# A change to a kernel

A Trainium2 kernel in raw Bass. Each change is traced through the code before it is run; then its result is given, and at the end why.

## The inputs

From the reference program:

~~~python
kernel_name = 'mk_gnn_preln_d4_gnn_r32_3c4fb7'
~~~

The reference program's inputs, by name, type and shape:

~~~text
x: float32 [3125, 64]
src: int32 [100000]
dst: int32 [100000]
edge_attr_3: float32 [100000, 3]
edge_weight: float32 [100000]
L0_gnn_W1p: float32 [128, 64]
L0_gnn_b1p: float32 [128]
L0_gnn_W1n: float32 [128, 64]
L0_gnn_b1n: float32 [128]
L0_gnn_W2p: float32 [64, 128]
L0_gnn_b2p: float32 [64]
L0_gnn_W2n: float32 [64, 128]
L0_gnn_b2n: float32 [64]
L2_gnn_W: float32 [64, 64]
L2_gnn_b: float32 [64]
L3_gnn_Wd1: float32 [3, 64]
L3_gnn_bd1: float32 [64]
L3_gnn_g1: float32 [64]
L3_gnn_b1: float32 [64]
L3_gnn_Wd2: float32 [64, 64]
L3_gnn_bd2: float32 [64]
L3_gnn_g2: float32 [64]
L3_gnn_b2: float32 [64]
L3_gnn_W1: float32 [64, 64]
L3_gnn_W2: float32 [64, 64]
L3_gnn_W3: float32 [64, 64]
~~~

## The kernel

This version passes the check below. Parts that the changes do not touch are left out, as marked.

~~~python
import concourse.bass as bass
from concourse import mybir
from contextlib import ExitStack
N_NODES, D = 3125, 64
NP, NT = 125, 25
N_EDGES = 100000
GROUP, CPG = 512, 4
BATCH = 2 * GROUP
NB = -(-N_EDGES // BATCH)
NB += NB % 2
EP = NB * BATCH
HALF = EP // 2
EC = EP // 128
TURNS = NB // 2
FREE = 2
BIG = 1.0e30
# ... lines 17 to 22 left out
POS = {0: 0, 1: 1, 5: 2, 6: 3, 2: 0, 3: 1, 4: 2}
KIND = {0: 0, 1: 0, 5: 0, 6: 0, 2: 1, 3: 1, 4: 1}
EPS = 1e-5
def gnn_kernel(nc, x, src_seq, src_half, src_cols, dst_cols, dst_pad, dst_prev, w_seq, w_rows, attr, W1pT, b1p, W1nT, b1n,
# ... lines 27 to 30 left out
    with ExitStack() as ctx:
        def sb(name, shape, dt=f32):
            return ctx.enter_context(nc.sbuf_tensor(name, shape, dt))
        def sem(name):
            return ctx.enter_context(nc.semaphore(name))
# ... lines 36 to 38 left out
        T128A = dram("table128a", (N_NODES, 128))
        T64 = dram("table64", (N_NODES, D))
        W1T = dram("w1_table", (N_NODES, D))
# ... lines 42 to 53 left out
        xs = sb("xs", [128, NT, D])
        h = sb("h", [128, NT, D])
        acc = sb("acc", [128, NT, D])
        sq = sb("sq", [128, NT, D])
        tab = sb("tab", [128, NT, 128])
# ... lines 59 to 63 left out
        dinv2 = sb("dinv2", [128, NT, 2])
        dinv1 = sb("dinv1", [128, NT])
        endn = sb("endn", [128, NT])
        nt_a = sb("nt_a", [128, NT])
# ... lines 68 to 70 left out
        sd = sb("sd", [128, NT])
        degs = sb("degs", [128, NT, 2])
        sdegs = sb("sdegs", [128, NT, 3])
        gates = sb("gates", [128, NT])
        end_i = sb("end_i", [128, NT], i32)
# ... lines 76 to 83 left out
        b2d = sb("b2d", [128, D])
# ... lines 85 to 106 left out
        Z = sb("Z", [128, NT * NCOL // 4])
        R_COLS = 2 * 8 * 128 * 2 + 2 * BATCH + 10 * GROUP
# ... lines 109 to 146 left out
        attr_t = carve(GROUP)[0:6, :]
        yc, sqd = ([carve(GROUP), carve(GROUP)] for _ in range(2))
        lnv, rsd, yn, d1, d2 = (carve(GROUP) for _ in range(5))
# ... lines 150 to 176 left out
        dT = carve(2 * GROUP).rearrange("p (h e) -> p h e", h=2)
        hold, lg, dm, lm, rr, ee, ev = (carve(GROUP) for _ in range(7))
        nbig = carve(2 * GROUP).rearrange("p (h e) -> p h e", h=2)
        mx = carve(2 * (GROUP + 1)).rearrange("p (h e) -> p h e", h=2)
        ss = carve(2 * GROUP).rearrange("p (h e) -> p h e", h=2)
        nn = carve(2 * GROUP).rearrange("p (h e) -> p h e", h=2)
        midw = carve(128)
        rows192 = Z[:, 0:NT * 192]
        arow = sb("arow", [128, 192])
# ... lines 186 to 203 left out
        deg_ready = sem("deg_ready")
        deg_sd = sem("deg_sd")
        dwprep = sem("dwprep")
        dwdma = sem("dwdma")
# ... lines 208 to 214 stand in the diff
        mid_r = sem("mid_r")
        mid_t = sem("mid_t")
        arow_r = sem("arow_r")
        fin_ready = sem("fin_ready")
        fin_w = sem("fin_w")
        z_ready = sem("z_ready")
        z_tr = sem("z_tr")
        z_sb = sem("z_sb")
# ... lines 223 to 225 left out
        mm_read = sem("mm_read")
        chain = sem("chain")
        keep_in = [[sem(f"keep_in_{k}{i}") for i in range(2)] for k in ("main", "general")]
        idx_in = [[sem(f"idx_in_{k}{i}") for i in range(2)] for k in ("main", "general")]
# ... lines 230 to 244 left out
        carry0 = [sem(f"carry0_{k}") for k in ("main", "general")]
        weighted = sem("weighted")
        transposed = [sem(f"transposed_{k}") for k in ("main", "general")]
        scanned = [sem(f"scanned_{k}") for k in ("main", "general")]
        back = [sem(f"back_{k}") for k in ("main", "general")]
        evac = [sem(f"evac_{k}") for k in ("main", "general")]
        out_done = [[sem(f"out_done_{k}{i}") for i in range(2)] for k in ("main", "general")]
# ... lines 252 to 264 left out
        l_ready = sem("l_ready")
# ... lines 266 to 271 left out
        ev_ready = sem("ev_ready")
        sums_ready = sem("sums_ready")
        def ready(b):
            return b + 1 + FREE
        def freed(b):
            return b + 1
        WIDTH = [128, 128, D, D, D, D, 128]
        TABLE = [T128, T128, T64, T64, T64, T64, T128]
        STATES = [S128, S128, S64, S64, S64, S64, S192]
        N_LOADS = 34
        def seq_rows(S, w):
            return S[0:EP, :].rearrange("(i u p c) w -> i p u (c w)", u=2, p=128, c=CPG)
        half_rows = S192[0:EP, :].rearrange("(u i p c) w -> i p u (c w)", u=2, p=128, c=CPG)
        starts_rows = STARTS[0:EP, :].rearrange("(u i p c) w -> u i p c w", u=2, p=128, c=CPG)
# ... lines 286 to 293 stand in the diff
            if p not in (1, 5):
                return [(None, None)] * 2
            T = n + (TURNS if p == 5 else 0)
            turns_before = 2 if p == 5 or not isinstance(n, int) else n
# ... lines 298 to 307 left out
            return PS[0:NP, (4, 6, 5)[k // 2], (k % 2) * 256:(k % 2) * 256 + NT * WIN]
        def t_slot(p, s):
            return PS[:, 0:2, :] if p < 2 else PS[:, 2 * s:2 * s + 2, :]
        def u_slot(p, s):
# ... lines 312 to 317 stand in the diff
        def round_slot(r, g):
            return banks(2 * ((NG * r + g) % 4), 2).rearrange("p (t w) -> p t w", t=4)
        block = ctx.enter_context(nc.Block())
        @block.sync
        def _(sp):
# ... lines 323 to 332 left out
            load(xs[0:NP], x.rearrange("(t p) d -> p t d", p=NP))
# ... lines 334 to 339 left out
            load(bias1[:], b1p.unsqueeze(1))
            load(bias1n[:], b1n.unsqueeze(1))
# ... lines 342 to 349 left out
            for u in range(2):
                q = slice(64 * u, 64 * u + 64)
                load(Wd2b[q, q], Wd2)
                load(bdc[q, 0:1], bd1.unsqueeze(1))
                load(bdc[q, 1:2], bd2.unsqueeze(1))
                load(gcol[q, 0:1], g1.unsqueeze(1))
                load(gcol[q, 1:2], g2.unsqueeze(1))
            load(midn[:], dst_pad[HALF:HALF + 1].partition_broadcast(128))
            for u in range(2):
                q = slice(64 * u, 64 * u + 64)
                sp.dma_start(bcol[q, 0:1], b1.unsqueeze(1)).then_inc(dwdma, 16)
                sp.dma_start(bcol[q, 1:2], b2.unsqueeze(1)).then_inc(dwdma, 16)
# ... lines 362 to 378 left out
            sp.wait_ge(dwprep, 1)
            sp.dma_start(WC, Wd1r[:]).then_inc(dwdma, 16)
            sp.wait_ge(dwdma, 96)
            sp.dma_start(Wd1b[0:3, 0:64], WC).then_inc(dwdma, 16)
# ... lines 383 to 393 stand in the diff
                def batch_loads(n, s, first):
                    b = n * 2 + s
                    if not first:
                        sp.wait_ge(gathered[p][s], n * 128)
                        sp.nop(nofuse=True)
                    sp.dma_start(idx[:, s, :], table[bass.ds(b, 1)].rearrange("o p k -> (o p) k")).then_inc(idx_in[kd][s], 16)
                    if p < 6:
                        sp.wait_ge(scanned[kd], freed(b0 + b))
                        sp.nop(nofuse=True)
                        sp.dma_start(keep[:, s, :], KEEP[bass.ds(b * BATCH, BATCH)].partition_broadcast(128)
                                     ).then_inc(keep_in[kd][s], 16)
                    else:
                        sp.wait_ge(transposed[kd], freed(b0 + b))
                        sp.nop(nofuse=True)
                        for u in range(2):
                            sp.dma_start(Dw[:, s, :, u, :],
                                         starts_rows[u][bass.ds(b, 1)].rearrange("o p c w -> (o p) c w")
                                         ).then_inc(l3_in[s], 16)
                        sp.dma_start(dT[:, s, :], DENC[:, bass.ds(b * GROUP, GROUP)]).then_inc(l3_in[s], 16)
                        sp.wait_ge(m_ready, freed(b))
                        sp.nop(nofuse=True)
                        for u in range(2):
                            sp.dma_start(keep[64 * u:64 * u + 64, s, 0:GROUP],
                                         KEEP[bass.ds(b * GROUP + u * HALF, GROUP)].partition_broadcast(64)
                                         ).then_inc(keep_in[kd][s], 16)
                    if p in (1, 5) and s == 0:
# ... lines 420 to 423 left out
                        for u in range(2):
                            sp.dma_start(attr_t[3 * u:3 * u + 3, :],
                                         attr[u][:, bass.ds(j * GROUP, GROUP)]).then_inc(attr_in, 16)
# ... lines 427 to 435 left out
                for p in (2, 3, 4):
                    pass_loads(p)
            pass_loads(5)
            pass_loads(6)
# ... lines 440 to 448 stand in the diff
            nc.gpsimd.iota(nid_i[:], pattern=[[NP, NT]], base=0, channel_multiplier=1).then_inc(consts, 1)
            pool.wait_ge(consts, 2)
            nc.gpsimd.affine_select(out=ident[:], in_=ident[:], compare_op=ALU.not_equal, fill=1.0, base=0,
                                    pattern=[[-1, 128]], channel_multiplier=1).then_inc(consts, 1)
# ... lines 453 to 455 left out
            for t in range(NT):
                nc.gpsimd.indirect_dma_start(blkrows[0:NP, t, :], None, blocks,
                                             bass.IndirectOffsetOnAxis(blk_i[0:NP, t:t + 1], 0)).then_inc(blk_rows, 16)
            pool.wait_ge(last_ready, 1)
            pool.wait_ge(q_w, 16)
            for t in range(NT):
                nc.gpsimd.indirect_dma_start(q4n[0:NP, t, :], None, Q4,
                                             bass.IndirectOffsetOnAxis(last_i[0:NP, t:t + 1], 0)).then_inc(q_rows, 16)
# ... lines 464 to 470 stand in the diff
                        nc.gpsimd.indirect_dma_start(STARTS, bass.IndirectOffsetOnAxis(start_i[0:NP, t:t + 1], 0),
                                                     acc[0:NP, t, :], None).then_inc(starts_w, 16)
                    nc.gpsimd.indirect_dma_start(midw[:, 64:128], None, W1T,
                                                 bass.IndirectOffsetOnAxis(midn[:], 0)).then_inc(mid_r, 16)
                pool.nop(nofuse=True)
                with pool.Fori(0, TURNS) as n:
                    for s in range(2):
                        pool.wait_ge(idx_in[kd][s], n * 16 + 16 * (TURNS * pos + 1))
                        pool.nop(nofuse=True)
                        pool.wait_ge(transposed[kd], n * 2 + freed(NB * pos + s))
                        pool.nop(nofuse=True)
                        for k in range(8):
                            to = (k % CPG) * 2 + k // CPG if p == 6 else k
                            table = T128A if p == 6 and k < CPG else TABLE[p]
                            nc.gpsimd.indirect_dma_start(ring[:, s, to, 0:w], None, table,
                                                         bass.IndirectOffsetOnAxis(idx[:, s, k:k + 1], 0)
                                                         ).then_inc(gathered[p][s], 16)
                for s in range(2):
                    pool.wait_ge(out_done[kd][s], 16 * (TURNS * (pos + 1) + 1))
                if p == 0:
                    pool.wait_ge(zeroed, 16 * 16)
# ... lines 492 to 501 stand in the diff
            with pool.If(pool.value_load(flag[0:1, 0:1], min_val=0, max_val=1) != 0):
                for p in (2, 3, 4):
                    pass_gathers(p)
# ... lines 505 to 507 left out
        def _(pe):
# ... lines 509 to 521 left out
            def forward(p, b, s, gather_count):
                w, kd = WIDTH[p], KIND[p]
# ... lines 524 to 526 left out
                pe.wait_ge(scanned[kd], ready(b - 1) if p < 2 else freed(b))
# ... lines 528 to 533 left out
                last.then_inc(transposed[kd], 1)
            def backward(p, b, s):
                w, kd = WIDTH[p], KIND[p]
                pe.wait_ge(scanned[kd], ready(b))
                pe.wait_ge(evac[kd], ready(b - 1) if p < 2 else freed(b))
                pe.nop(nofuse=True)
                for k in range(8):
                    u, c = k // CPG, k % CPG
                    i = SC[0:w, s, u * GROUP:(u + 1) * GROUP].rearrange("p (q c) -> p q c", c=CPG)[:, :, c]
                    last = nc.tensor.transpose(u_slot(p, s)[:, k * w:(k + 1) * w], i, ident[0:w, 0:w])
                last.then_inc(back[kd], 1)
# ... lines 545 to 564 left out
            def encode_q(layer, j):
                pe.wait_ge(sq_ready[layer], j + 1)
                before = (1, j - 1) if layer == 0 else (0, j + 2)
                if layer == 1 and isinstance(j, int) and j == NB - 1:
                    before = (1, j)
                if not (isinstance(before[1], int) and before[1] < 1):
# ... lines 571 to 579 stand in the diff
                                                   ident[0:NP, 0:NP])
                    last.then_inc(z_tr, 1)
                turn(0)
                for g, (t0, m) in enumerate(groups):
                    G0 = NG * k + g
                    if g + 1 < NG:
                        turn(g + 1)
                    pe.wait_ge(z_sb, G0 + 1)
                    lhs = zT[:, G0 % 2, :]
                    if k == 0:
                        if g >= 2:
                            pe.wait_ge(h1_sb, g - 1)
                        nc.tensor.matmul(PS[:, 2 + g % 2, 0:m * NP], Wcat[:], zT[:, G0 % 2, 0:m * NP],
                                         start=True, stop=True).then_inc(h1_mm, 1)
                        pe.wait_ge(h1_sb, g + 1)
                        lhs = h1T[:, G0 % 2, :]
                    if G0 >= 2:
                        pe.wait_ge(mm_read, G0 - 1)
                    ow = rhs.shape[-1]
                    for t in range(m):
                        bank, col = (4 + 2 * (G0 % 2) + t // 2, (t % 2) * ow)
# ... lines 601 to 603 left out
            def edge_pass(p):
                b0 = NB * POS[p]
                def turn(n):
                    for s, (P, Q) in enumerate(encoder_parts(p, n)):
# ... lines 608 to 610 left out
                        if Q:
                            encode_q(*Q)
# ... lines 613 to 619 left out
            project(0, 128, rows_of(0), W2cat[:])
# ... lines 621 to 624 left out
            general = pe.value_load(flag[0:1, 0:1], min_val=0, max_val=1)
            with pe.If(general == 0):
                for r in range(3):
                    for g, (t0, m) in enumerate(groups):
                        if NG * r + g >= 4:
                            pe.wait_ge(r_read, NG * r + g - 3)
                        for t in range(m):
                            targets = slice((t0 + t) * NP, (t0 + t) * NP + 128)
                            for q in range(NT):
                                if g == 0 and t == 0 and q % 4 == 0:
                                    pe.wait_ge(split, NG * r + q // 4 + 1)
# ... lines 636 to 638 left out
            with pe.If(general != 0):
# ... lines 640 to 642 left out
            for P, Q in encoder_tail:
                if P:
                    encode_p(*P)
                if Q:
                    encode_q(*Q)
            project(1, D, h, LWT[:])
            project(2, D, h, W123[:])
            b0 = NB * POS[6]
            pe.wait_ge(mid_r, 16)
            nc.tensor.matmul(PS[:, 7, 0:1], midw, ident[:, 0:1], start=True, stop=True).then_inc(mid_t, 1)
            def forward6(b, i, s, turn):
                pe.wait_ge(l3_in[s], turn * 48 + 48)
                pe.wait_ge(l_ready, i + 1)
# ... lines 656 to 659 left out
                pe.wait_ge(ev_ready, i + 1)
# ... lines 661 to 667 left out
                for u, part in ((0, slice(0, 64)), (1, slice(192, 256))):
                    for c in range(CPG):
                        cols = PS[64 * u:64 * u + 64, 2 + s, :].rearrange("p (q c) -> p q c", c=CPG)[:, :, c]
                        last = nc.tensor.matmul(cols, Gs[:, c, part], ident[:], start=False, stop=(c == CPG - 1),
                                                skip_group_check=True)
                last.then_inc(transposed[0], 1)
            def backward6(b, s):
                pe.wait_ge(sums_ready, b + 1 - b0)
                pe.wait_ge(evac[0], ready(b - 1))
                for q, t in enumerate((mx[:, s, 1:GROUP + 1], ss[:, s, :], nn[:, s, :])):
# ... lines 678 to 691 left out
        def _(act):
# ... lines 693 to 696 left out
            std(1, var[0:NP], sd[0:NP], ln_var, ln_sd, eps[0:NP])
            def store(p, b, s, turn):
                w, kd = WIDTH[p], KIND[p]
                act.wait_ge(back[kd], ready(b))
                act.wait_ge(out_done[kd][s], turn * 16 + 16 * (TURNS * POS[p] + 1))
                o = O[:, s * 1024:s * 1024 + 8 * w]
                nc.scalar.copy(o, u_slot(p, s)[:, 0:8 * w]).then_inc(evac[kd], 1)
                act.wait_ge(evac[kd], ready(b))
                dst = seq_rows(STATES[p], w)[bass.ds(turn * 2 + s, 1)].rearrange("o p u e -> (o p) u e")
                act.dma_start(dst, o.rearrange("p (u e) -> p u e", u=2)).then_inc(out_done[kd][s], 16)
# ... lines 707 to 709 left out
            def encode_q1(layer, j):
# ... lines 711 to 713 left out
                nc.scalar.activation(rsd, lnv, ACT.Exp, scale=-0.5).then_inc(sd_ready[layer], 1)
            def encode_q2(layer, j):
# ... lines 716 to 720 left out
                if layer == 1:
                    act.wait_ge(gelu_ready[1], j + 1)
                    act.dma_start(DENC[:, bass.ds(j * GROUP, GROUP)], d2).then_inc(d_w, 16)
            def take(k, zw):
                for g, (t0, m) in enumerate(groups):
                    G0 = NG * k + g
                    act.wait_ge(z_tr, G0 + 1)
                    if G0 >= 2:
                        act.wait_ge(mm_done, G0 - 1)
                    nc.scalar.copy(zT[0:zw, G0 % 2, 0:m * NP], PS[0:zw, G0 % 2, 0:m * NP]).then_inc(z_sb, 1)
                    if k == 0:
                        act.wait_ge(h1_mm, g + 1)
                        nc.scalar.activation(h1T[:, G0 % 2, 0:m * NP], PS[:, 2 + g % 2, 0:m * NP], ACT.Relu,
# ... lines 734 to 741 left out
            def edge_pass(p):
                b0 = NB * POS[p]
                def turn(n):
                    for s, (P, Q) in enumerate(encoder_parts(p, n)):
                        if Q:
                            encode_q1(*Q)
                        if P:
                            encode_p(*P)
                        if Q:
                            encode_q2(*Q)
# ... lines 752 to 765 left out
            std(2, var[0:NP], sd[0:NP], ln_var, ln_sd, eps[0:NP])
            act.wait_ge(flag_ready, 1)
            general = act.value_load(flag[0:1, 0:1], min_val=0, max_val=1)
            with act.If(general != 0):
                for p in (2, 3, 4):
                    edge_pass(p)
            std(3, var[0:NP], sd[0:NP], ln_var, ln_sd, eps[0:NP])
            edge_pass(5)
            for P, Q in encoder_tail:
                if P:
                    encode_p(*P)
                if Q:
                    encode_q1(*Q)
                    encode_q2(*Q)
            take(1, D)
            std(4, var[0:NP], sd[0:NP], ln_var, ln_sd, eps[0:NP])
            take(2, D)
            b0 = NB * POS[6]
            def reset_term(turn, s):
                act.wait_ge(keep_in[0][s], turn * 32 + (16 * TURNS * POS[6] + 32))
                nc.scalar.activation(nbig[:, s, :], keep[:, s, 0:GROUP], ACT.Identity,
                                     bias=bigcol[:], scale=BIG).then_inc(nbig_ready, 1)
            def exps(i):
                act.wait_ge(dm_ready, i + 1)
                nc.scalar.activation(rr, dm, ACT.Exp).then_inc(exp_ready, 1)
                act.wait_ge(lm_ready, i + 1)
                nc.scalar.activation(ee, lm, ACT.Exp).then_inc(exp_ready, 1)
            def store6(b, i, s, turn):
                act.wait_ge(back[0], ready(b))
                act.wait_ge(out_done[0][s], turn * 16 + 16 * (TURNS * POS[6] + 1))
# ... lines 796 to 800 left out
                act.dma_start(half_rows[bass.ds(i, 1)].rearrange("o p u e -> (o p) u e"),
# ... lines 802 to 808 left out
                reset_term(n + 1, 0)
                exps(n * 2 + 2)
                store6(n * 2 + (b0 + 1), n * 2 + 1, 1, n)
                reset_term(n + 1, 1)
# ... lines 813 to 821 stand in the diff
        @block.vector
        def _(dve):
            v = nc.vector
            steps = [0]
            def link(ins):
                steps[0] += 1
                ins.then_inc(chain, 1)
                dve.wait_ge(chain, steps[0])
            TT, TS, STT = v.tensor_tensor, v.tensor_scalar, v.scalar_tensor_tensor
# ... lines 831 to 836 left out
            v.memset(bigcol[:], -BIG)
# ... lines 838 to 852 left out
            link(TS(wq[:, :, 1], wq[:, :, 0], -1.0, 0.0, ALU.mult, ALU.max))
            link(TS(wq[:, :, 0], wq[:, :, 0], 0.0, None, ALU.max))
# ... lines 855 to 857 left out
            TS(wpn[:, 0, :], wr, 0.0, None, ALU.max)
            link(TS(wpn[:, 1, :], wr, -1.0, 0.0, ALU.mult, ALU.max))
            for q in range(3):
                link(v.tensor_tensor_scan(sc[:, q, :], keepf, wpn[:, q, :], 0.0, ALU.mult, ALU.add))
            link(v.tensor_reduce(kmin[:], keepf, AX.X, ALU.min))
            link(v.tensor_copy(T3[:], sc[:, :, EC - 1]))
            link(TS(K3[:], T3[:], 0.0, kmin[:], ALU.mult, ALU.add))
# ... lines 865 to 876 left out
            for t in range(NT):
                link(TS(junk[0:NP, :], blast[0:NP, :], nid[0:NP, t:t + 1], None, ALU.is_le, ALU.add,
                        accum_out=nt_a[0:NP, t:t + 1]))
            v.tensor_copy(blk_i[0:NP], nt_a[0:NP]).then_inc(blk_ready, 1)
            dve.wait_ge(blk_rows, 16 * NT)
            blkf = tab[0:NP]
            link(TT(blkf, blkrows[0:NP], bc(nid[0:NP], 128), ALU.is_le))
            link(v.tensor_reduce(nt_b[0:NP], blkf, AX.X, ALU.add))
            link(STT(endn[0:NP], nt_a[0:NP], 128.0, nt_b[0:NP], ALU.mult, ALU.add))
            link(TS(nt_a[0:NP], endn[0:NP], -1.0, 0.0, ALU.add, ALU.max))
            v.tensor_copy(last_i[0:NP], nt_a[0:NP]).then_inc(last_ready, 1)
            dve.wait_ge(q_rows, 16 * NT)
            link(TT(valid[0:NP], q4n[0:NP, :, 3], nid[0:NP], ALU.is_equal))
            link(TT(q4n[0:NP, :, 0:3], q4n[0:NP, :, 0:3], bc(valid[0:NP], 3), ALU.mult))
            link(v.tensor_copy(cnt[0:NP], q4n[0:NP, :, 2]))
            link(TS(nt_b[0:NP], endn[0:NP], -1.0 - EP, None, ALU.add))
            link(TT(nt_b[0:NP], nt_b[0:NP], valid[0:NP], ALU.mult))
            link(TS(nt_b[0:NP], nt_b[0:NP], float(EP), None, ALU.add))
            link(v.tensor_copy(end_i[0:NP], nt_b[0:NP]))
            link(TS(nt_a[0:NP], nid[0:NP], float(EP), None, ALU.add))
            link(TT(nt_b[0:NP], endn[0:NP], cnt[0:NP], ALU.subtract))
            link(TT(nt_b[0:NP], nt_b[0:NP], nt_a[0:NP], ALU.subtract))
            link(TT(nt_b[0:NP], nt_b[0:NP], valid[0:NP], ALU.mult))
            link(TT(nt_b[0:NP], nt_b[0:NP], nt_a[0:NP], ALU.add))
            link(v.tensor_copy(start_i[0:NP], nt_b[0:NP]))
            link(TS(q4n[0:NP, :, 0:2], q4n[0:NP, :, 0:2], 1.0, None, ALU.add))
            link(TS(degs[0:NP], q4n[0:NP, :, 0:2], 0.0, None, ALU.is_gt))
# ... lines 904 to 906 left out
            link(v.reciprocal(sdegs[0:NP], sdegs[0:NP]))
            link(TT(dinv2[0:NP], sdegs[0:NP, :, 0:2], degs[0:NP], ALU.mult))
            link(TT(dinv1[0:NP], sdegs[0:NP, :, 2], valid[0:NP], ALU.mult))
            link(TS(dinv1s[0:NP], dinv1[0:NP], COUNT_SCALE, None, ALU.mult))
            dve.wait_ge(dwdma, 80)
            link(v.tensor_copy(midn_f[:], midl[:]))
            link(TS(gates[0:NP], nid[0:NP], midn_f[0:NP], None, ALU.is_equal))
            link(TS(nt_a[0:NP], endn[0:NP], float(HALF), None, ALU.is_gt))
            link(TT(gates[0:NP], gates[0:NP], nt_a[0:NP], ALU.mult))
            TS(Wcat[64:128, :], Wcat[64:128, :], -1.0, None, ALU.mult)
            TS(nident[:], ident[:], -1.0, None, ALU.mult)
            TT(bias1[:], bias1[:], bias1n[:], ALU.subtract)
            link(TT(b2d[:], b2bc[:, 0, :], b2bc[:, 1, :], ALU.subtract))
            link(v.tensor_reduce(wm[0:3], Wd1r[:], AX.X, ALU.add))
            link(TS(wm[0:3], wm[0:3], 1.0 / D, None, ALU.mult))
            TS(Wd1r[:], Wd1r[:], wm[0:3], None, ALU.subtract).then_inc(dwprep, 1)
            dve.wait_ge(dwprep, 1)
            for u in range(2):
                q = slice(64 * u, 64 * u + 64)
                link(v.tensor_reduce(wm[q], Wd2b[q, q], AX.X, ALU.add))
                link(TS(wm[q], wm[q], 1.0 / D, None, ALU.mult))
                link(TS(Wd2b[q, q], Wd2b[q, q], wm[q], None, ALU.subtract))
            TT(Cm[:], ident[:], Vm[:], ALU.subtract).then_inc(dwprep, 1)
            dve.wait_ge(dwpe, 1)
            v.tensor_copy(bdcc[:], PS[:, 4, 0:2]).then_inc(dwprep, 1)
            def layernorm(k):
                X, Hn, Sq = xs[0:NP], h[0:NP], sq[0:NP]
                link(v.tensor_reduce(mean[0:NP], X, AX.X, ALU.add))
                link(TS(mean[0:NP], mean[0:NP], 1.0 / D, None, ALU.mult))
                link(TT(Hn, X, bc(mean[0:NP], D), ALU.subtract))
                link(TT(Sq, Hn, Hn, ALU.mult))
                link(v.tensor_reduce(var[0:NP], Sq, AX.X, ALU.add))
# ... lines 939 to 951 stand in the diff
            link(v.tensor_copy(dstf, dst_ci))
            link(TS(tpart, srcf, -float(NP // 2), 1.0 / NP, ALU.add, ALU.mult))
            link(TS(tpart, tpart, ROUND, None, ALU.add))
            link(TS(tpart, tpart, -ROUND, None, ALU.add))
            link(STT(srow[:], tpart, -float(NP), srcf, ALU.mult, ALU.add))
            link(v.tensor_copy(base_bc, banks(6, 2)[:, 0:EC]))
            link(TT(dstf, dstf, base_bc, ALU.subtract))
            link(STT(qcol[:], tpart, float(WIN), dstf, ALU.mult, ALU.add))
            link(TT(scr[0:1, :], brow[0:1, :], base_bc[0:1, :], ALU.subtract))
            link(v.tensor_reduce(span[:], scr[0:1, :], AX.X, ALU.max))
            TS(span[:], span[:], float(WIN - 1), None, ALU.is_gt).then_inc(cnt_prep, 1)
            v.engine_nop().then_inc(scanned[0], FREE)
            v.engine_nop().then_inc(scanned[1], FREE)
            v.engine_nop().then_inc(back[0], FREE)
            v.engine_nop().then_inc(back[1], FREE)
            v.engine_nop().then_inc(evac[0], FREE)
            v.engine_nop().then_inc(evac[1], FREE)
            v.engine_nop().then_inc(transposed[0], FREE)
            v.engine_nop().then_inc(transposed[1], FREE)
            v.engine_nop().then_inc(m_ready, FREE)
            v.engine_nop().then_inc(counted, FREE)
            v.engine_nop().then_inc(inited, 1)
            def hot_rows(p, c):
                for k in range(CPB[p]):
                    TS(hot_p[:, k, :], cols200[:, 0:NP], srow[:, bass.ds(c + k, 1)], None, ALU.is_equal)
                    last = TS(hot_q[:, k, :], cols200[:], qcol[:, bass.ds(c + k, 1)], None, ALU.is_equal)
                last.then_inc(hot, 1)
            def add_counts(p, b, c, firsts):
                dve.wait_ge(paired, b + 1)
                for k in range(CPB[p]):
                    window = cnt8[0:NP, :, bass.ds(firsts[k], WIN)]
                    dve.wait_ge(counted, ready(c + (k - 1)))
                    TT(window, window, count_slot(k).rearrange("p (t j) -> p t j", j=WIN), ALU.add).then_inc(counted, 1)
            def edge_pass(p):
                w, kd = WIDTH[p], KIND[p]
                b0 = NB * POS[p]
                v.memset(SC[:, 1, BATCH - 1:BATCH], 0.0).then_inc(carry0[kd], 1)
                dve.wait_ge(carry0[kd], POS[p] + 1)
                def turn(n):
                    for s, (P, Q) in enumerate(encoder_parts(p, n)):
                        b = n * 2 + (b0 + s)
                        if p < 2:
                            dve.wait_ge(gathered[p][s], n * 128 + 128)
                            g = G[:, s].rearrange("p k (q d) -> p (k q) d", q=2)
                            ww = wq[:, bass.ds(n * 16 + 8 * s, 8), :].rearrange("p k q -> p (k q)")
                            TT(g, g, bc(ww, D), ALU.mult).then_inc(weighted, 1)
                            chunk = n * (2 * CPB[p]) + (s * CPB[p] + p * NB * CPB[0])
                            _, firsts = nc.values_load_multi_w_load_instructions(
                                win_base[0:1, bass.ds(chunk, CPB[p])], engines=[mybir.EngineType.DVE],
# ... lines 1001 to 1003 left out
                        dve.wait_ge(keep_in[kd][s], n * 16 + 16 * (TURNS * POS[p] + 1))
                        dve.wait_ge(transposed[kd], ready(b))
                        dve.wait_ge(back[kd], freed(b))
                        dve.wait_ge(scanned[kd], ready(b - 1))
                        v.tensor_tensor_scan(SC[0:w, s, :], keep[0:w, s, :],
                                             t_slot(p, s).rearrange("p b e -> p (b e)")[0:w, :],
                                             SC[0:w, 1 - s, BATCH - 1:BATCH],
                                             ALU.mult, ALU.max if p == 5 else ALU.add).then_inc(scanned[kd], 1)
                        if p < 2:
                            add_counts(p, b, chunk, firsts)
                        encode(None, Q)
                all_turns(dve, p, turn)
            def encode(P, Q):
                if P:
# ... lines 1018 to 1020 left out
                        dve.wait_ge(yn_ready[layer], j)
                    TS(yc[layer], PS[:, 5, :], bdcc[:, layer:layer + 1], None, ALU.add).then_inc(yc_ready[layer], 1)
                if Q:
# ... lines 1024 to 1038 stand in the diff
                    o = PS[0:NP, 4 + 2 * (g % 2) + t // 2, (t % 2) * 128:(t % 2) * 128 + 128]
# ... lines 1040 to 1061 stand in the diff
            link(TS(flag_f[:], PS[0:1, 6, 0:1], 0.0, span[:], ALU.is_gt, ALU.max))
            v.tensor_copy(flag[:], flag_f[:]).then_inc(flag_ready, 1)
            layernorm(2)
            link(v.tensor_copy(acc[0:NP], h[0:NP]))
            link(TT(tab[0:NP, :, 0:64], h[0:NP], bc(dinv1[0:NP], D), ALU.mult))
            dve.wait_ge(flag_ready, 1)
            general = dve.value_load(flag[0:1, 0:1], min_val=0, max_val=1)
            with dve.If(general == 0):
# ... lines 1070 to 1074 left out
                def split_rows(r, t0, m):
                    X = tab[0:NP, t0:t0 + m, 0:64]
                    high, mid, low = (parts[r % 2][0:NP, t0:t0 + m, 64 * i:64 * i + 64] for i in range(3))
                    step(v.tensor_copy(high, X))
                    step(TT(X, X, high, ALU.subtract))
                    step(v.tensor_copy(mid, X))
                    step(TT(X, X, mid, ALU.subtract))
                    v.tensor_copy(low, X).then_inc(split, 1)
                for t0, m in groups:
                    split_rows(0, t0, m)
                dve.wait_ge(split, NG)
                for r in range(3):
                    for g, (t0, m) in enumerate(groups):
                        Y = tab[0:NP, t0:t0 + m, 0:64]
                        dve.wait_ge(r_mm, NG * r + g + 1)
                        v.tensor_reduce(Y, round_slot(r, g)[0:NP, 0:m, 0:192].rearrange("p t (q d) -> p t d q", q=3),
                                        AX.X, ALU.add).then_inc(r_read, 1)
                        dve.wait_ge(r_read, NG * r + g + 1)
                        step(TT(Y, Y, bc(dinv1s[0:NP, t0:t0 + m], D), ALU.mult))
                        step(TT(acc[0:NP, t0:t0 + m], acc[0:NP, t0:t0 + m], Y, ALU.add))
                        if r < 2:
                            step(TT(Y, Y, bc(dinv1[0:NP, t0:t0 + m], D), ALU.mult))
                            split_rows(r + 1, t0, m)
            with dve.If(general != 0):
                slow = [0]
                def step(ins):
# ... lines 1101 to 1123 stand in the diff
                for t in range(m):
                    o = PS[0:NP, 4 + 2 * (G0 % 2) + t // 2, (t % 2) * 64:(t % 2) * 64 + 64]
                    last = TT(xs[0:NP, t0 + t, :], xs[0:NP, t0 + t, :], o, ALU.add)
                last.then_inc(mm_read, 1)
# ... lines 1128 to 1134 stand in the diff
                for t in range(m):
                    o = PS[0:NP, 4 + 2 * (G0 % 2) + t // 2, (t % 2) * 192:(t % 2) * 192 + 192]
                    v.tensor_copy(acc[0:NP, t0 + t, :], o[:, 0:64])
                    v.tensor_copy(rows_of(0)[:, t0 + t, 0:64], o[:, 128:192])
# ... lines 1139 to 1152 stand in the diff
            with dve.Fori(0, TURNS) as n:
                for s in range(2):
                    i = n * 2 + s
                    kp = keep[:, s, 0:GROUP]
                    dve.wait_ge(keep_in[0][s], n * 32 + (16 * TURNS * POS[6] + 32))
                    dve.wait_ge(transposed[0], ready(i + b0))
                    v.tensor_tensor_scan(hold, kp, PS[:, 0, :], hold[:, GROUP - 1:GROUP],
                                         ALU.mult, ALU.add).then_inc(hold_ready, 1)
                    dve.wait_ge(hold_ready, i + 1)
                    TT(lg, PS[:, 1, :], hold, ALU.add).then_inc(l_ready, 1)
                    dve.wait_ge(back[0], freed(i + b0))
                    v.tensor_copy(mx[:, s, 0:1], mx[:, 1 - s, GROUP:GROUP + 1]).then_inc(mcol_ready, 1)
                    dve.wait_ge(l_ready, i + 2)
                    dve.wait_ge(mcol_ready, i + 1)
                    dve.wait_ge(nbig_ready, i + 1)
                    v.tensor_tensor_scan(mx[:, s, 1:GROUP + 1], nbig[:, s, :], lg, mx[:, s, 0:1],
                                         ALU.add, ALU.max).then_inc(m_ready, 1)
                    dve.wait_ge(m_ready, ready(i))
                    TT(dm, mx[:, s, 0:GROUP], mx[:, s, 1:GROUP + 1], ALU.subtract).then_inc(dm0_ready, 1)
                    dve.wait_ge(dm0_ready, i + 1)
                    TT(dm, dm, nbig[:, s, :], ALU.add).then_inc(dm_ready, 1)
                    TT(lm, lg, mx[:, s, 1:GROUP + 1], ALU.subtract).then_inc(lm_ready, 1)
                    dve.wait_ge(exp_ready, i * 2 + 2)
                    TT(ev, PS[:, 2 + s, :], ee, ALU.mult).then_inc(ev_ready, 1)
                    v.tensor_tensor_scan(ss[:, s, :], rr, ee, ss[:, 1 - s, GROUP - 1:GROUP], ALU.mult, ALU.add)
# ... lines 1178 to 1205 stand in the diff
      ('L2b', 'L2_gnn_b', False), ('Wd1', 'L3_gnn_Wd1', False), ('bd1', 'L3_gnn_bd1', False),
      ('g1', 'L3_gnn_g1', False), ('b1', 'L3_gnn_b1', False), ('Wd2', 'L3_gnn_Wd2', False),
      ('bd2', 'L3_gnn_bd2', False), ('g2', 'L3_gnn_g2', False), ('b2', 'L3_gnn_b2', False),
      ('W1', 'L3_gnn_W1', False), ('W2', 'L3_gnn_W2', False), ('W3', 'L3_gnn_W3', False)]
# ... lines 1210 to 1246 left out
~~~

## The check

Each version is built for the chip and then run in the instruction-level simulator with its race detector on. The run must end, and the outputs must be finite and agree with the reference within bounds. A version can fail by a data race, a semaphore race, a deadlock, NaN or inf, wrong values, a read of memory that it has not written, or a refusal by the build. The simulator fills memory that was never written with NaN and refuses most reads of bytes that still belong to an earlier tile.

## Change 1, to the kernel above

~~~diff
--- before.py
+++ after.py
@@ -208,7 +208,9 @@
         dwpe = sem("dwpe")
         tab_ready = [sem(f"tab_ready_{k}") for k in ("main", "general")]
         tab_w = [sem(f"tab_w_{k}") for k in ("main", "general")]
-        node_rows = [sem(f"node_rows_{k}") for k in ("main", "general")]
+        node_rows = [[sem(f"node_rows_{k}{i}") for i in range(3)] for k in ("main", "general")]
+        merge_ready = sem("merge_ready")
+        merge_exp = sem("merge_exp")
         zeroed = sem("zeroed")
         zrow_w = sem("zrow_w")
         starts_w = sem("starts_w")
@@ -286,8 +288,8 @@
         def rows_of(p):
             w = 192 if p == 6 else WIDTH[p]
             return (rows192 if p == 6 else rows)[0:NP, 0:NT * w].rearrange("p (t w) -> p t w", t=NT)
-        def flat(a):
-            return a[0:NP].rearrange("p t d -> p (t d)")
+        def node_view(table, part):
+            return table.rearrange("(t p) w -> p t w", p=NP)[:, part]
         def bc(a, n):
             return a.unsqueeze(2).to_broadcast([a.shape[0], a.shape[1], n])
         def encoder_parts(p, n):
@@ -312,6 +314,7 @@
             return banks(2, 2) if p < 2 else PS[:, 4 + 2 * s, :]
         groups = [(4 * g, min(4, NT - 4 * g)) for g in range(-(-NT // 4))]
         NG = len(groups)
+        thirds = [(0, 8), (8, 8), (16, NT - 16)]
         def counts_piece(k):
             n = NT * NCOL // 10
             return retyped(Z[0:NP], u8)[:, k * n:(k + 1) * n]
@@ -383,11 +386,14 @@
             sp.dma_start(Wd1b[3:6, 64:128], WC).then_inc(dwdma, 16)
             def pass_loads(p):
                 w, kd = WIDTH[p], KIND[p]
-                sp.wait_ge(tab_ready[kd], POS[p] + 1)
-                sp.dma_start(TABLE[p].rearrange("(t p) w -> p t w", p=NP), tab[0:NP, :, 0:w]).then_inc(tab_w[kd], 16)
+                for k, (t0, m) in enumerate(thirds):
+                    part = slice(t0, t0 + m)
+                    sp.wait_ge(tab_ready[kd], 3 * POS[p] + k + 1)
+                    sp.dma_start(node_view(TABLE[p], part), tab[0:NP, part, 0:w]).then_inc(tab_w[kd], 16)
+                    if p == 6:
+                        sp.dma_start(node_view(T128A, part), rows_of(0)[:, part]).then_inc(tab_w[kd], 16)
+                        sp.dma_start(node_view(W1T, part), acc[0:NP, part]).then_inc(tab_w[kd], 16)
                 if p == 6:
-                    sp.dma_start(T128A.rearrange("(t p) w -> p t w", p=NP), rows_of(0)).then_inc(tab_w[kd], 16)
-                    sp.dma_start(W1T.rearrange("(t p) w -> p t w", p=NP), acc[0:NP]).then_inc(tab_w[kd], 16)
                     sp.wait_ge(starts_w, 16 * NT)
                 table = src_half if p == 6 else src_seq
                 b0 = NB * POS[p]
@@ -440,9 +446,11 @@
             for s in range(2):
                 sp.wait_ge(out_done[0][s], 16 * (4 * TURNS + 1))
             sp.dma_start(arow[0:NP, :], S192[HALF - 1].partition_broadcast(NP)).then_inc(arow_r, 16)
-            sp.wait_ge(fin_ready, 1)
-            sp.dma_start(out.rearrange("(t p) d -> p t d", p=NP), xs[0:NP]).then_inc(fin_w, 16)
-            sp.wait_ge(fin_w, 16)
+            for k, (t0, m) in enumerate(thirds):
+                part = slice(t0, t0 + m)
+                sp.wait_ge(fin_ready, k + 1)
+                sp.dma_start(node_view(out, part), xs[0:NP, part]).then_inc(fin_w, 16)
+            sp.wait_ge(fin_w, 48)
         @block.gpsimd
         def _(pool):
             nc.gpsimd.memset(ident[:], 0.0).then_inc(consts, 1)
@@ -464,7 +472,7 @@
             def pass_gathers(p):
                 w, kd, pos = WIDTH[p], KIND[p], POS[p]
                 ring = G6 if p == 6 else G
-                pool.wait_ge(tab_w[kd], 16 * (pos + 1) + (32 if p == 6 else 0))
+                pool.wait_ge(tab_w[kd], 48 * (pos + 1) + (96 if p == 6 else 0))
                 if p == 6:
                     pool.wait_ge(zeroed, 16 * 16)
                     for t in range(NT):
@@ -492,10 +500,11 @@
                 if p == 6:
                     pool.wait_ge(zrow_w, 16)
                 dst_rows = rows_of(p)
-                for t in range(NT):
-                    nc.gpsimd.indirect_dma_start(dst_rows[:, t, :], None, STATES[p],
-                                                 bass.IndirectOffsetOnAxis(end_i[0:NP, t:t + 1], 0)
-                                                 ).then_inc(node_rows[kd], 16)
+                for k, (t0, m) in enumerate(thirds):
+                    for t in range(t0, t0 + m):
+                        nc.gpsimd.indirect_dma_start(dst_rows[:, t, :], None, STATES[p],
+                                                     bass.IndirectOffsetOnAxis(end_i[0:NP, t:t + 1], 0)
+                                                     ).then_inc(node_rows[kd][k], 16)
             pass_gathers(0)
             pass_gathers(1)
             pool.wait_ge(flag_ready, 1)
@@ -571,9 +580,10 @@
                     pe.wait_ge(sd_ready[before[0]], before[1])
                 nc.tensor.matmul(PS[:, 7, :], Vm[:], sqd[layer], start=True, stop=True).then_inc(v_ready[layer], 1)
             def project(k, zw, src, rhs):
-                pe.wait_ge(z_ready, k + 1)
                 def turn(g):
                     t0, m = groups[g]
+                    if g in (0, 2, 4):
+                        pe.wait_ge(z_ready, 3 * k + g // 2 + 1)
                     G0 = NG * k + g
                     for t in range(m):
                         last = nc.tensor.transpose(PS[0:zw, G0 % 2, t * NP:(t + 1) * NP], src[0:NP, t0 + t, 0:zw],
@@ -813,9 +823,10 @@
             exps(NB - 1)
             store6(b0 + NB - 2, NB - 2, 0, TURNS - 1)
             store6(b0 + NB - 1, NB - 1, 1, TURNS - 1)
-            act.wait_ge(z_ready, 4)
-            nc.scalar.activation(flat(h), flat(h), ACT.Exp).then_inc(z_sb, 1)
-            nc.scalar.activation(flat(acc), flat(acc), ACT.Exp).then_inc(z_sb, 1)
+            for k, (t0, m) in enumerate(thirds):
+                act.wait_ge(merge_ready, k + 1)
+                for a in (h, acc):
+                    nc.scalar.activation(a[0:NP, t0:t0 + m], a[0:NP, t0:t0 + m], ACT.Exp).then_inc(merge_exp, 1)
             for s in range(2):
                 act.wait_ge(out_done[0][s], 16 * (TURNS * 4 + 1))
             act.wait_ge(d_w, 16 * (NB + 1))
@@ -939,13 +950,12 @@
                 TS(var[0:NP], var[0:NP], 1.0 / D, None, ALU.mult).then_inc(ln_var, 1)
                 dve.wait_ge(ln_sd, k)
                 link(v.reciprocal(sd[0:NP], sd[0:NP]))
-                link(TT(Hn, Hn, bc(sd[0:NP], D), ALU.mult))
-                link(TS(Hn, Hn, 0.0, None, ALU.max))
+                link(STT(Hn, Hn, 0.0, bc(sd[0:NP], D), ALU.max, ALU.mult))
             def wide(a):
                 return a.rearrange("p t (q d) -> p t q d", q=2)
             layernorm(1)
             link(TT(tab[0:NP, :, 0:64], h[0:NP], bc(dinv2[0:NP, :, 0], D), ALU.mult))
-            TT(tab[0:NP, :, 64:128], h[0:NP], bc(dinv2[0:NP, :, 1], D), ALU.mult).then_inc(tab_ready[0], 1)
+            TT(tab[0:NP, :, 64:128], h[0:NP], bc(dinv2[0:NP, :, 1], D), ALU.mult).then_inc(tab_ready[0], 3)
             dve.wait_ge(consts, 4)
             link(v.tensor_copy(cols200[:], cols_i[:]))
             link(v.tensor_copy(srcf, src_ci))
@@ -1024,15 +1034,20 @@
                     layer, j = Q
                     dve.wait_ge(sd_ready[layer], j + 1)
                     TT(yn, yc[layer], rsd, ALU.mult).then_inc(yn_ready[layer], 1)
-            def node_rows_in(p):
-                dve.wait_ge(node_rows[KIND[p]], 16 * NT * (POS[p] + 1))
+            def node_rows_in(p, k):
+                dve.wait_ge(node_rows[KIND[p]][k], 16 * thirds[k][1] * (POS[p] + 1))
+            def table_part_done(g, count):
+                if g in (1, 3, NG - 1):
+                    dve.wait_ge(mm_read, count)
+                    v.engine_nop().then_inc(tab_ready[0], 1)
             dve.wait_ge(cnt_zero, 1)
             edge_pass(0)
-            node_rows_in(0)
-            R = rows_of(0)
-            link(TT(R, R, tab[0:NP], ALU.add))
-            link(TT(R[:, :, 0:64], R[:, :, 0:64], bc(dinv2[0:NP, :, 0], D), ALU.mult))
-            TT(R[:, :, 64:128], R[:, :, 64:128], bc(dinv2[0:NP, :, 1], D), ALU.mult).then_inc(z_ready, 1)
+            for k, (t0, m) in enumerate(thirds):
+                node_rows_in(0, k)
+                R = rows_of(0)[:, t0:t0 + m]
+                link(TT(R, R, tab[0:NP, t0:t0 + m], ALU.add))
+                link(TT(R[:, :, 0:64], R[:, :, 0:64], bc(dinv2[0:NP, t0:t0 + m, 0], D), ALU.mult))
+                TT(R[:, :, 64:128], R[:, :, 64:128], bc(dinv2[0:NP, t0:t0 + m, 1], D), ALU.mult).then_inc(z_ready, 1)
             for g, (t0, m) in enumerate(groups):
                 dve.wait_ge(mm_done, g + 1)
                 for t in range(m):
@@ -1040,22 +1055,23 @@
                     last = TT(tab[0:NP, t0 + t, :].rearrange("p (q d) -> p q d", q=2),
                               o.rearrange("p (q d) -> p q d", q=2), bc(dinv2[0:NP, t0 + t, :], D), ALU.mult)
                 last.then_inc(mm_read, 1)
-            dve.wait_ge(mm_read, NG)
-            v.engine_nop().then_inc(tab_ready[0], 1)
+                table_part_done(g, g + 1)
             edge_pass(1)
             dve.wait_ge(counted, ready(EC - 1))
             dve.wait_ge(back[0], ready(2 * NB - 1))
             for k in range(ACT_CHECKS, 10):
                 link(TS(chk_junk2[0:NP], counts_piece(k), CMAX - 0.5, None, ALU.is_gt, ALU.add,
                         accum_out=chk[0:NP, k:k + 1]))
-            node_rows_in(1)
-            R = rows_of(1)
-            link(TT(R, R, tab[0:NP], ALU.add))
-            link(TT(R[:, :, 0:64], R[:, :, 0:64], bc(dinv2[0:NP, :, 0], D), ALU.mult))
-            link(TT(R[:, :, 64:128], R[:, :, 64:128], bc(dinv2[0:NP, :, 1], D), ALU.mult))
-            link(TT(sq[0:NP], R[:, :, 0:64], R[:, :, 64:128], ALU.subtract))
-            link(TT(sq[0:NP], sq[0:NP], b2d[0:NP].unsqueeze(1).to_broadcast([NP, NT, D]), ALU.add))
-            link(STT(xs[0:NP], sq[0:NP], 0.0, xs[0:NP], ALU.max, ALU.add))
+            for k, (t0, m) in enumerate(thirds):
+                node_rows_in(1, k)
+                part = slice(t0, t0 + m)
+                R, S, X = rows_of(1)[:, part], sq[0:NP, part], xs[0:NP, part]
+                link(TT(R, R, tab[0:NP, part], ALU.add))
+                link(TT(R[:, :, 0:64], R[:, :, 0:64], bc(dinv2[0:NP, part, 0], D), ALU.mult))
+                link(TT(R[:, :, 64:128], R[:, :, 64:128], bc(dinv2[0:NP, part, 1], D), ALU.mult))
+                link(TT(S, R[:, :, 0:64], R[:, :, 64:128], ALU.subtract))
+                link(TT(S, S, b2d[0:NP].unsqueeze(1).to_broadcast([NP, m, D]), ALU.add))
+                link(STT(X, S, 0.0, X, ALU.max, ALU.add))
             dve.wait_ge(checked, ACT_CHECKS)
             v.tensor_reduce(chk1[0:NP], chk[0:NP], AX.X, ALU.add).then_inc(chk_sum, 1)
             dve.wait_ge(chk_tot, 1)
@@ -1101,23 +1117,26 @@
                     slow[0] += 1
                     ins.then_inc(chain_general, 1)
                     dve.wait_ge(chain_general, slow[0])
-                v.engine_nop().then_inc(tab_ready[1], 1)
+                v.engine_nop().then_inc(tab_ready[1], 3)
                 for p in (2, 3, 4):
                     edge_pass(p)
-                    node_rows_in(p)
+                    for k in range(3):
+                        node_rows_in(p, k)
                     R = rows_of(p)
                     step(TT(R, R, bc(dinv1[0:NP], D), ALU.mult))
                     step(TT(acc[0:NP], acc[0:NP], R, ALU.add))
                     if p < 4:
-                        TT(tab[0:NP, :, 0:64], R, bc(dinv1[0:NP], D), ALU.mult).then_inc(tab_ready[1], 1)
+                        TT(tab[0:NP, :, 0:64], R, bc(dinv1[0:NP], D), ALU.mult).then_inc(tab_ready[1], 3)
             link(STT(xs[0:NP], acc[0:NP], 0.25, xs[0:NP], ALU.mult, ALU.add))
             layernorm(3)
-            v.tensor_copy(tab[0:NP, :, 0:64], h[0:NP]).then_inc(tab_ready[0], 1)
+            v.tensor_copy(tab[0:NP, :, 0:64], h[0:NP]).then_inc(tab_ready[0], 3)
             edge_pass(5)
             for P, Q in encoder_tail:
                 encode(P, Q)
-            node_rows_in(5)
-            TT(h[0:NP], h[0:NP], rows_of(5), ALU.add).then_inc(z_ready, 1)
+            for k, (t0, m) in enumerate(thirds):
+                node_rows_in(5, k)
+                H = h[0:NP, t0:t0 + m]
+                TT(H, H, rows_of(5)[:, t0:t0 + m], ALU.add).then_inc(z_ready, 1)
             for g, (t0, m) in enumerate(groups):
                 G0 = NG + g
                 dve.wait_ge(mm_done, G0 + 1)
@@ -1128,7 +1147,13 @@
             dve.wait_ge(mm_read, 2 * NG)
             link(TT(xs[0:NP], xs[0:NP], Lb[0:NP].unsqueeze(1).to_broadcast([NP, NT, D]), ALU.add))
             layernorm(4)
-            v.engine_nop().then_inc(z_ready, 1)
+            v.engine_nop().then_inc(z_ready, 3)
+            v.memset(midw[:, 0:64], 0.0)
+            v.memset(mx[:, 1, GROUP:GROUP + 1], -BIG)
+            v.memset(ss[:, 1, GROUP - 1:GROUP], 0.0)
+            link(v.memset(nn[:, 1, GROUP - 1:GROUP], 0.0))
+            v.engine_nop().then_inc(l_ready, 1)
+            v.engine_nop().then_inc(ev_ready, FREE)
             for g, (t0, m) in enumerate(groups):
                 G0 = 2 * NG + g
                 dve.wait_ge(mm_done, G0 + 1)
@@ -1139,14 +1164,7 @@
                     v.tensor_copy(rows_of(0)[:, t0 + t, 64:128], o[:, 64:128])
                     last = v.tensor_copy(tab[0:NP, t0 + t, :], o[:, 64:192])
                 last.then_inc(mm_read, 1)
-            dve.wait_ge(mm_read, 3 * NG)
-            v.memset(midw[:, 0:64], 0.0)
-            v.memset(mx[:, 1, GROUP:GROUP + 1], -BIG)
-            v.memset(ss[:, 1, GROUP - 1:GROUP], 0.0)
-            link(v.memset(nn[:, 1, GROUP - 1:GROUP], 0.0))
-            v.engine_nop().then_inc(l_ready, 1)
-            v.engine_nop().then_inc(ev_ready, FREE)
-            v.engine_nop().then_inc(tab_ready[0], 1)
+                table_part_done(g, G0 + 1)
             dve.wait_ge(mid_t, 1)
             link(v.tensor_copy(hold[:, GROUP - 1:GROUP], PS[:, 7, 0:1]))
             b0 = NB * POS[6]
@@ -1178,28 +1196,30 @@
                     dve.wait_ge(ev_ready, i + 3)
                     v.tensor_tensor_scan(nn[:, s, :], rr, ev, nn[:, 1 - s, GROUP - 1:GROUP],
                                          ALU.mult, ALU.add).then_inc(sums_ready, 1)
-            node_rows_in(6)
             dve.wait_ge(arow_r, 16)
-            R = rows_of(6)
-            mB, sB, nB = R[:, :, 0:64], R[:, :, 64:128], R[:, :, 128:192]
-            A = arow[0:NP].unsqueeze(1).to_broadcast([NP, NT, 192])
-            H, C, Q = h[0:NP], acc[0:NP], sq[0:NP]
-            link(TS(nt_a[0:NP], gates[0:NP], -1.0, BIG, ALU.add, ALU.mult))
-            link(TT(C, A[:, :, 0:64], bc(gates[0:NP], D), ALU.mult))
-            link(TT(C, C, bc(nt_a[0:NP], D), ALU.add))
-            link(TT(Q, mB, C, ALU.max))
-            link(TT(H, mB, Q, ALU.subtract))
-            TT(C, C, Q, ALU.subtract).then_inc(z_ready, 2)
-            dve.wait_ge(z_sb, 3 * NG + 2)
-            link(TT(sB, sB, H, ALU.mult))
-            link(TT(nB, nB, H, ALU.mult))
-            link(TT(Q, C, A[:, :, 64:128], ALU.mult))
-            link(TT(sB, sB, Q, ALU.add))
-            link(TT(Q, C, A[:, :, 128:192], ALU.mult))
-            link(TT(nB, nB, Q, ALU.add))
-            link(v.reciprocal(sB, sB))
-            link(TT(nB, nB, sB, ALU.mult))
-            TT(xs[0:NP], xs[0:NP], nB, ALU.add).then_inc(fin_ready, 1)
+            for k, (t0, m) in enumerate(thirds):
+                node_rows_in(6, k)
+                part = slice(t0, t0 + m)
+                R = rows_of(6)[:, part]
+                mB, sB, nB = R[:, :, 0:64], R[:, :, 64:128], R[:, :, 128:192]
+                A = arow[0:NP].unsqueeze(1).to_broadcast([NP, m, 192])
+                H, C, Q, X = h[0:NP, part], acc[0:NP, part], sq[0:NP, part], xs[0:NP, part]
+                link(TS(nt_a[0:NP, part], gates[0:NP, part], -1.0, BIG, ALU.add, ALU.mult))
+                link(TT(C, A[:, :, 0:64], bc(gates[0:NP, part], D), ALU.mult))
+                link(TT(C, C, bc(nt_a[0:NP, part], D), ALU.add))
+                link(TT(Q, mB, C, ALU.max))
+                link(TT(H, mB, Q, ALU.subtract))
+                TT(C, C, Q, ALU.subtract).then_inc(merge_ready, 1)
+                dve.wait_ge(merge_exp, 2 * k + 2)
+                link(TT(sB, sB, H, ALU.mult))
+                link(TT(nB, nB, H, ALU.mult))
+                link(TT(Q, C, A[:, :, 64:128], ALU.mult))
+                link(TT(sB, sB, Q, ALU.add))
+                link(TT(Q, C, A[:, :, 128:192], ALU.mult))
+                link(TT(nB, nB, Q, ALU.add))
+                link(v.reciprocal(sB, sB))
+                link(TT(nB, nB, sB, ALU.mult))
+                TT(X, X, nB, ALU.add).then_inc(fin_ready, 1)
 _W = [('W1pT', 'L0_gnn_W1p', True), ('b1p', 'L0_gnn_b1p', False), ('W1nT', 'L0_gnn_W1n', True),
       ('b1n', 'L0_gnn_b1n', False), ('W2pT', 'L0_gnn_W2p', True), ('b2p', 'L0_gnn_b2p', False),
       ('W2nT', 'L0_gnn_W2n', True), ('b2n', 'L0_gnn_b2n', False), ('L2WT', 'L2_gnn_W', True),
~~~

### Trace

**Step 1. Hunks in order.**
- `node_rows` becomes three semaphores per kind; `merge_ready` and `merge_exp` are new.
- `flat` goes; `node_view` and `thirds = [(0, 8), (8, 8), (16, NT - 16)]` arrive.
- `pass_loads`: table writes from `tab`, `rows`, `acc` in thirds; `tab_ready` and `tab_w` rescaled.
- SP end: `out` written in thirds; `fin_ready`, `fin_w`.
- Pool: `tab_w` wait rescaled; end gathers count on `node_rows[kd][k]`.
- PE `project`: `z_ready` waits move into `turn`.
- ACT: exponentials per third.
- `layernorm`: two operations fused into one STT.
- DVE: thirds after passes 0, 1, 5, 6; `table_part_done`; memsets and the `l_ready`/`ev_ready` seeds move ahead of the third projection's evacuation.

**Step 2. Do thirds and groups line up?** NT = 25, so NG = 7, with groups starting at 0, 4, 8, 12, 16, 20, 24, the last with m = 1. Thirds cover tiles 0–7, 8–15, 16–24. Groups 0–1 end third 0, groups 2–3 third 1, groups 4–6 third 2. `if g in (1, 3, NG - 1)` therefore fires after the right group, and PE's `if g in (0, 2, 4)` waits at each third's first group.

**Step 3. `tab_ready` counts.** SP waits for `3 * POS[p] + k + 1`.
- Pass 0: 1, 2, 3, met by `.then_inc(tab_ready[0], 3)`.
- Pass 1 (POS 1): 4, 5, 6, met by `table_part_done(g, g + 1)`.
- Pass 5 (POS 2): 7–9, met by the copy's +3.
- Pass 6 (POS 3): 10–12, met by `table_part_done(g, G0 + 1)`.
- General passes 2, 3, 4: 3, 6, 9, from one nop with 3 and two TT with 3.

Each nop follows `dve.wait_ge(mm_read, count)`. With G0 = 14 + g, counts are 16, 18, 21, exactly DVE's own increments by then. The totals agree.

**Step 4. `tab_w` with several DMAs in flight.** The DMA page of the Trainium skill warns that an intermediate count does not say which transfer has landed. Pool waits for `48 * (pos + 1) + (96 if p == 6 else 0)`: 48, 96, 144, then 288. Pass 6 issues nine DMAs, 144 more, so 288 is every DMA issued. No later pass can add beforehand, since its `tab_ready` comes after that pass's gathers. The full sum closes it. `fin_w` at 48 is likewise all three.

**Step 5. `node_rows`.** Each third owns a semaphore. After pass 0 the counts are 128, 128, 144; `16 * thirds[k][1] * (POS[p] + 1)` gives the same. Pass 6 gives 512, 512, 576 after four passes. Each is a full total, so DVE may write third 0 while gathers fill third 1: the bytes are disjoint.

**Step 6. `z_ready` and PE prefetch.** Projection 0 waits for 1, 2, 3; projection 1 for 4, 5, 6; projection 2 for 7, 8, 9. DVE adds three after pass 0, three after pass 5 and 3 by nop. Could `turn(2)`, emitted before group 1's matmuls, lock up? DVE finishes all thirds before its first `mm_done` wait, so PE always gets its count.

The half `R[:, :, 0:64]` is linked before the TT that increments, so both halves are complete. Do the early transposes meet a busy PSUM bank? Banks 0–1 were read by DVE's scans, earlier in its stream. Banks 2–3 were copied by ACT before `out_done`, on which Pool's gathers wait. `add_counts` readers also precede. After pass 5 the encoder tail precedes the increment on DVE. Closed.

**Step 7. Partial table writes against readers.** SP reads `tab` third 0 while DVE writes third 1; `rows_of(0)` and `acc` are likewise split along t. Passes 0 and 1 share `T128`; is a pass 0 gather still reading it? All were waited for through `gathered[p][s]` before the scans, so no. The next write of `acc` after the W1T read is in the merge, behind Pool's 288 wait and pass 6's gathers.

**Step 8. Moved seeds.** `l_ready` once followed `mm_read` 3·NG. Now it fires before DVE has emptied banks 4–7 of projection 2. Can PE overwrite them? The matmul into `PS[:, 7, 0:1]` waits `mid_r`, which follows Pool's 288 and hence `tab_ready` 12, after the last evacuation. `forward6` waits `l3_in[s]`, loaded by SP only after `tab_ready` 12 too. Those chains replace the old one.

The midw matmul reads `midw[:, 0:64]`: the memset is ahead of `link`, then tables, then `mid_r`. Ordered.

**Step 9. Moved memsets.** Do `midw`, `mx`, `ss`, `nn` alias something live? Formerly they ran before SP read `tab`, `rows`, `acc`, so aliasing those would have spoiled the tables already. Encoder buffers: `layernorm(4)` waits `ln_sd` from ACT's `std(4)`, after its encoder tail, and `mm_done` 14 follows PE's. The last `d2` DMA into DENC had no visible order against either position. The added concurrency is projection 2's `zT`; its allocation is left out, so no finding rests on it.

**Step 10. Layernorm.** `STT(Hn, Hn, 0.0, bc(sd[0:NP], D), ALU.max, ALU.mult)` computes max(Hn, 0)·sd. The reciprocal of a standard deviation is positive, so this equals the old relu of the product. Both inputs are SBUF from partition 0, so the Vector page's two-quadrant hang does not apply. The free shape is 25 × 64, with a zero step as TT already used.

**Step 11. Merge.** For k = 0, H is linked and C increments `merge_ready` to 1; ACT does h then acc, `merge_exp` 2; DVE waits `2 * k + 2` = 2. Middle: 4; last: 6. Q is overwritten only after that wait, so C − Q has finished reading it. `A` has shape [NP, m, 192], and its slices match. `fin_ready` rises 1, 2, 3, and SP sends only that third of `xs`. Removing the old `z_sb` + 2 strands no printed wait, as `dve.wait_ge(z_sb, 3 * NG + 2)` goes too.

**Step 12. Pass 1 tail and resources.** `dinv2[0:NP, part, 0]` is [NP, m], and `bc` takes its shape. `b2d` broadcasts over m; X is a disjoint part of `xs`. Six semaphores are added against the 256 on the core, of which some are reserved; the total is not fully printed, but the visible ones leave room.

**Step 13. Weighing.** Every count closes and no fault was found. The riskiest new access is PE's reuse of the banks with `l_ready` seeded early, closed by `sp.wait_ge(tab_ready[kd], 3 * POS[p] + k + 1)` ahead of the `l3_in` loads. What remains is aliasing in unseen allocations. The forecast is a pass.

Verdict before the run: it passes the check (chance of passing: 87 in 100).

### Result

The version passed the check.

## Why change 1 passed

A near version failed with a data race:

~~~text
RaceCondition: Single-core race (core 0)
READ(Z) without proper synchronization with prior op WRITE(Z) which is DVE instruction #3786, but this READ is only synchronized with DVE instructions through #3785.
Prior Instruction I-7386 : DVE Memset out=[dt.float32@Z_set+14850:[[19600, 128], [1, 64]]] mode=Const constant=0 
Current Instruction I-4681 :  PE Matmult wait:S[mid_r]>=16 out=[dt.float32@PS_set+3584:[[4096, 128], [1, 1]]] in=[dt.float32@ident_set:[[128, 128], [1, 1]], dt.float32@Z_set+14850:[[19600, 128], [1, 128]]] start_tensor_calc=True stop_tensor_calc=True tile_size=(128, 128) tile_position=(0, 0)  update:S[mid_t]++1
~~~

From that version to this one:

~~~diff
--- before.py
+++ after.py
@@ -1149,4 +1149,10 @@
             layernorm(4)
             v.engine_nop().then_inc(z_ready, 3)
+            v.memset(midw[:, 0:64], 0.0)
+            v.memset(mx[:, 1, GROUP:GROUP + 1], -BIG)
+            v.memset(ss[:, 1, GROUP - 1:GROUP], 0.0)
+            link(v.memset(nn[:, 1, GROUP - 1:GROUP], 0.0))
+            v.engine_nop().then_inc(l_ready, 1)
+            v.engine_nop().then_inc(ev_ready, FREE)
             for g, (t0, m) in enumerate(groups):
                 G0 = 2 * NG + g
@@ -1160,10 +1166,4 @@
                 last.then_inc(mm_read, 1)
                 table_part_done(g, G0 + 1)
-            v.memset(midw[:, 0:64], 0.0)
-            v.memset(mx[:, 1, GROUP:GROUP + 1], -BIG)
-            v.memset(ss[:, 1, GROUP - 1:GROUP], 0.0)
-            link(v.memset(nn[:, 1, GROUP - 1:GROUP], 0.0))
-            v.engine_nop().then_inc(l_ready, 1)
-            v.engine_nop().then_inc(ev_ready, FREE)
             dve.wait_ge(mid_t, 1)
             link(v.tensor_copy(hold[:, GROUP - 1:GROUP], PS[:, 7, 0:1]))
~~~

The place most easily broken is the clear of `midw[:, 0:64]`, because the PE reads all of `midw` in `nc.tensor.matmul(PS[:, 7, 0:1], midw, ...)` and waits only for `mid_r`. This change removed the `tab_ready` increment that used to follow the memsets. The last increment now comes from `table_part_done(g, G0 + 1)` inside the evacuation loop. From there the order runs through `tab_ready` 12, SP's table writes, `tab_w` 288, Pool's gather and `mid_r` to the PE, so it covers only DVE work placed before that last nop.

In the passing version `v.memset(midw[:, 0:64], 0.0)` and `link(v.memset(nn[:, 1, GROUP - 1:GROUP], 0.0))` stand before the loop, so every later increment carries the clear.

The near version had the memsets after the loop. Its message names I-7386, a 64-column memset at `Z_set+14850`, against I-4681, the 128-column matmul waiting on `mid_r`. The PE is ordered through DVE #3785 (likely the last `table_part_done` nop), and the memset is #3786.

The deciding rule comes from the message and the code: a semaphore chain orders only what precedes its increment. In the old kernel the memsets preceded `v.engine_nop().then_inc(tab_ready[0], 1)`, which protected them.

On a chip. No chip run of this version is shown, and a pass in the simulator leaves that open.

The trace in hindsight. Step 8 decided it: "the memset is ahead of `link`, then tables, then `mid_r`" is the chain whose absence the near run reports. Recounted: `tab_ready` ends at 12, `tab_w` at 18 × 16 = 288, the `mm_read` waits of the third projection are 16, 18 and 21, `node_rows` after four passes are 512, 512 and 576, and six semaphores are added.

Step 13 named the early `l_ready` seed and PE bank reuse as the riskiest access, although the near version failed on `midw`. Step 9 left aliasing in unseen allocations and the last `d2` DMA open; the run reported no fault there, for the simulator only. Steps 9 and 12 leaned on left-out lines.

To carry over. When a change moves a semaphore increment earlier or splits it into parts, list every write that used to stand before the old increment, and check that each still precedes the last new one on which its reader's wait chain depends.
